# Half-tile drain and store granularity: semaphore counts for accumulation, drain and store, and the order of waits at the start of a chunk

A Trainium2 kernel in raw Bass, reviewed for correctness before it was run.

## The reference

~~~python
import numpy as np
import jax
import jax.numpy as jnp
def _softmax(x, axis=-1):
    return jax.nn.softmax(x, axis=axis)
def _gelu(x):
    return jax.nn.gelu(x, approximate=True)
def _silu(x):
    return jax.nn.silu(x)
def _sigmoid(x):
    return jax.nn.sigmoid(x)
def _layernorm(x, axis=-1, eps=1e-05):
    m = jnp.mean(x, axis=axis, keepdims=True)
    v = jnp.var(x, axis=axis, keepdims=True)
    return (x - m) / jnp.sqrt(v + eps)
def _scatter_add(tgt, idx, src, axis=0):
    return tgt.at[idx].add(src)
def _segment_sum(src, seg, n):
    return jax.ops.segment_sum(src, seg, n)
kernel_name = 'mk_cond_resid_d1_seqx_r4_2a48d8'
def setup_inputs(seed: int=0):
    np.random.seed(seed)
    _w = jnp.asarray
    def _rec_inputs():
        import jax
        import jax.numpy as jnp
        _rk = jax.random.key(seed)
        x = -0.000125 + 0.9999 * jax.random.normal(jax.random.fold_in(_rk, 1), (8, 256, 1024), jnp.float32)
        _lenS = 256 - jax.random.randint(jax.random.fold_in(_rk, 7), (8,), 0, max(1, 256 // 4) + 1, jnp.int32)
        _lenS2 = 256 - jax.random.randint(jax.random.fold_in(_rk, 8), (8,), 0, max(1, 256 // 4) + 1, jnp.int32)
        itok_B_0_23 = jax.random.randint(jax.random.fold_in(_rk, 11), (8,), 0, 24, jnp.int32)
        return (x, itok_B_0_23)
    x, itok_B_0_23 = _rec_inputs()
    def _L0_cond_setup():
        import jax, jax.numpy as jnp
        import numpy as np
        R = 16
        ALPHA = 32
        SCALING = ALPHA / R
        SLOTS = 32
        IN_F = 1024
        OUT_F = 1024
        B, T = (8, 256)
        key = jax.random.key(seed)
        k1, k2, k3, k4, k5, k6 = jax.random.split(key, 6)
        x = jax.random.normal(k1, (B, T, IN_F), dtype=jnp.float32)
        adapter_mapping = jax.random.randint(k2, (B,), 0, SLOTS, dtype=jnp.int32)
        W = jax.random.normal(k3, (OUT_F, IN_F), dtype=jnp.float32) * 0.02
        b = jax.random.normal(k4, (OUT_F,), dtype=jnp.float32) * 0.02
        lora_As = jax.random.normal(k5, (SLOTS, IN_F, R), dtype=jnp.float32) * 0.02
        lora_Bs = jax.random.normal(k6, (SLOTS, R, OUT_F), dtype=jnp.float32) * 0.02
        return {'x': x, 'adapter_mapping': adapter_mapping, 'W': W, 'b': b, 'lora_As': lora_As, 'lora_Bs': lora_Bs}
    _L0_cond_all = _L0_cond_setup()
    _L0_cond_in = {k: v for k, v in _L0_cond_all.items() if k in ('W', 'b', 'lora_As', 'lora_Bs')}
    del _L0_cond_all
    return {'x': x, 'itok_B_0_23': itok_B_0_23, 'L0_cond_W': _L0_cond_in['W'], 'L0_cond_b': _L0_cond_in['b'], 'L0_cond_lora_As': _L0_cond_in['lora_As'], 'L0_cond_lora_Bs': _L0_cond_in['lora_Bs']}
def reference(x, itok_B_0_23, L0_cond_W, L0_cond_b, L0_cond_lora_As, L0_cond_lora_Bs):
    import jax
    import jax.numpy as jnp
    def _L0_cond_ref(x, adapter_mapping, W, b, lora_As, lora_Bs):
        import jax, jax.numpy as jnp
        import numpy as np
        R = 16
        ALPHA = 32
        SCALING = ALPHA / R
        SLOTS = 32
        IN_F = 1024
        OUT_F = 1024
        B, T = (8, 256)
        base_out = jnp.einsum('bti,oi->bto', x, W) + b
        A = lora_As[adapter_mapping]
        Bm = lora_Bs[adapter_mapping]
        lora_h = jnp.einsum('bti,bir->btr', x, A)
        lora_out = jnp.einsum('btr,bro->bto', lora_h, Bm)
        return base_out + lora_out * SCALING
    x = x + _L0_cond_ref(x, itok_B_0_23, L0_cond_W, L0_cond_b, L0_cond_lora_As, L0_cond_lora_Bs)
    return x
_drawn_inputs = setup_inputs
def setup_inputs(seed=0):
    import zlib
    import numpy as np
    out = dict(_drawn_inputs(seed))
    spreads = {}
    factors = {'L0_cond_b': 3.577}
    for name, (base, spread) in spreads.items():
        noise = np.random.default_rng([zlib.crc32(name.encode()), seed]).standard_normal(out[name].shape)
        drawn = base * np.exp(spread * noise) if base else spread * noise
        out[name] = jnp.asarray(drawn.astype(out[name].dtype))
    for name, factor in factors.items():
        out[name] = (out[name] * factor).astype(out[name].dtype)
    return out
~~~

## The kernel before

This version passed the check below.

~~~python
from contextlib import ExitStack
import concourse.bass as bass
import numpy as np
from concourse import mybir
from concourse.alu_op_type import AluOpType as ALU
F32 = mybir.dt.float32
F32R = mybir.dt.float32r
BF16 = mybir.dt.bfloat16
I32 = mybir.dt.int32
U32 = mybir.dt.uint32
ACT = mybir.ActivationFunctionType
P = 128
BATCH, T, D = 8, 256, 1024
SLOTS, R = 32, 16
SCALING = 32 / R
TILES = D // P
HALF = TILES // 2
N = 512
ROWS = N // T
CHUNKS = BATCH * T // N
Q = 32
PAIR = 2
BANK = [0, 1, 2, 3, 4, 5, 6, 4]
WARM, WARM_N = 18, 256
GRANT = TILES
def lora_linear_kernel(nc, x, idx, w, bias, lora_a, lora_b, out):
    with ExitStack() as ctx:
        def sb(name, shape, dt=F32):
            return ctx.enter_context(nc.sbuf_tensor(name, shape, dt))
        def sem(name):
            return ctx.enter_context(nc.semaphore(name))
        x_sb = sb("x_sb", [P, 2, TILES, N])
        x_hi = sb("x_hi", [P, 2, TILES, N], F32R)
        x_lo = sb("x_lo", [P, 2, TILES, N], F32R)
        w_raw = x_sb[:, 1, :, :]
        w_hi = sb("w_hi", [P, TILES, D], F32R)
        w_lo = sb("w_lo", [P, TILES, D], F32R)
        bias_sb = sb("bias_sb", [P, TILES])
        a_raw = sb("a_raw", [P, ROWS, TILES * R])
        a_cols = sb("a_cols", [P, ROWS, TILES, P], F32R)
        b_raw = sb("b_raw", [P, ROWS, D])
        b_rows = sb("b_rows", [P, 2, ROWS, D], F32R)
        hs = sb("hs", [P, N], F32R)
        warm = sb("warm", [P, WARM_N], BF16)
        idx_sb = sb("idx_sb", [P, BATCH], I32)
        lane = sb("lane", [P, 1], I32)
        lane_r = sb("lane_r", [P, 1], I32)
        a_at = sb("a_at", [P, BATCH], U32)
        b_at = sb("b_at", [P, BATCH], U32)
        acc = [ctx.enter_context(nc.psum_tensor(f"acc{n}", [P, N], F32)) for n in range(7)]
        h = ctx.enter_context(nc.psum_tensor("h", [P, N], F32))
        x0_loaded = [sem(f"x0_loaded{k}") for k in range(TILES)]
        x_loaded = sem("x_loaded")
        w_loaded = [sem(f"w_loaded{k}") for k in range(TILES)]
        bias_loaded = sem("bias_loaded")
        idx_loaded = sem("idx_loaded")
        warm_made = sem("warm_made")
        lane_made = sem("lane_made")
        lane_r_made = sem("lane_r_made")
        at_made = sem("at_made")
        a_gathered = [sem(f"a_gathered{row}") for row in range(ROWS)]
        b_gathered = [sem(f"b_gathered{row}") for row in range(ROWS)]
        w_hi_done = sem("w_hi_done")
        w_lo_done = sem("w_lo_done")
        x_hi_done = sem("x_hi_done")
        x_lo_done = sem("x_lo_done")
        a_hi_done = sem("a_hi_done")
        a_lo_done = sem("a_lo_done")
        b_hi_done = sem("b_hi_done")
        b_lo_done = sem("b_lo_done")
        h_done = sem("h_done")
        hs_hi_done = sem("hs_hi_done")
        hs_lo_done = sem("hs_lo_done")
        acc_done = sem("acc_done")
        drained = sem("drained")
        stored = sem("stored")
        def a_part(row, part):
            return a_cols[:, row, :, :].rearrange("p k (q s r) -> p k q s r", q=4, s=PAIR)[:, :, :, part, :]
        def a_source(row):
            return a_raw[:, row, :].rearrange("p (k a r) -> p k a r", k=TILES, a=1).to_broadcast([P, TILES, 4, R])
        def w_piece(tile, half, k):
            return tile[:, k, half * HALF * P:(half + 1) * HALF * P]
        block = ctx.enter_context(nc.Block())
        @block.sync
        def _(sp):
            for k in range(TILES):
                sp.dma_start(x_sb[:, 0, k, :], x[0, :, k * N:(k + 1) * N]).then_inc(x0_loaded[k], 16)
                sp.dma_start(w_raw[:, k, :], w[0, k]).then_inc(w_loaded[k], 16)
                if k == 0:
                    sp.dma_start(idx_sb[:], idx.to_broadcast([P, BATCH])).then_inc(idx_loaded, 16)
                    sp.dma_start(bias_sb[:], bias).then_inc(bias_loaded, 16)
            for k in range(TILES):
                sp.wait_ge(w_hi_done, k + 1)
                sp.wait_ge(w_lo_done, k + 1)
                sp.dma_start(w_raw[:, k, :], w[1, k]).then_inc(w_loaded[k], 16)
            sp.wait_ge(w_hi_done, 2 * TILES)
            sp.wait_ge(w_lo_done, 2 * TILES)
            sp.dma_start(x_sb[:, 1, :, :], x[1]).then_inc(x_loaded, 16)
            def store(c, buf):
                for j in range(TILES):
                    sp.wait_ge(drained, c * TILES + (GRANT + j + 1))
                    sp.dma_start(out[bass.ds(c, 1), :, j * N:(j + 1) * N], x_sb[:, bass.ds(buf, 1), j, :]
                                 ).then_inc(stored, 16)
            with sp.Fori(0, 2) as c:
                sp.wait_ge(x_loaded, (c + 1) * 16)
                store(c, c)
                sp.wait_ge(stored, (c + 1) * (16 * TILES))
                sp.dma_start(x_sb[:, bass.ds(c, 1), :, :], x[bass.ds(c + 2, 1)]).then_inc(x_loaded, 16)
            with sp.Fori(2, CHUNKS) as c:
                store(c, c - 2)
            sp.wait_ge(stored, CHUNKS * TILES * 16)
        @block.gpsimd
        def _(pool):
            nc.gpsimd.iota(lane[:], [[0, 1]], base=0, channel_multiplier=1).then_inc(lane_made, 1)
            def gather(c):
                if c >= 1:
                    pool.wait_ge(a_hi_done, c * ROWS)
                    pool.wait_ge(a_lo_done, c * ROWS)
                    pool.wait_ge(b_hi_done, c * ROWS)
                    pool.wait_ge(b_lo_done, c * ROWS)
                for raw, rows, at, gathered in ((a_raw, lora_a, a_at, a_gathered), (b_raw, lora_b, b_at, b_gathered)):
                    for row in range(ROWS):
                        b = c * ROWS + row
                        pool.indirect_dma_start(raw[:, row, :], None, rows,
                                                bass.IndirectOffsetOnAxis(ap=at[:, b:b + 1], axis=0)
                                                ).then_inc(gathered[row], 16)
            pool.wait_ge(at_made, 2)
            gather(0)
            for c in range(CHUNKS):
                for row in range(ROWS):
                    pool.wait_ge(a_gathered[row], 16 * (c + 1))
                    pool.wait_ge(b_gathered[row], 16 * (c + 1))
                if c >= 1:
                    pool.wait_ge(x_lo_done, c * TILES)
                    pool.wait_ge(x_loaded, 16 * c)
                    if c >= 2:
                        pool.wait_ge(acc_done, (c - 1) * TILES)
                    for k in range(TILES):
                        pool.wait_ge(x_hi_done, c * TILES + k + 1)
                        nc.gpsimd.tensor_tensor(x_lo[:, c % 2, k, :], x_sb[:, c % 2, k, :],
                                                x_hi[:, c % 2, k, :].bitcast(F32), ALU.subtract
                                                ).then_inc(x_lo_done, 1)
                for row in range(ROWS):
                    b = c * ROWS + row
                    pool.wait_ge(a_hi_done, b + 1)
                    nc.gpsimd.tensor_tensor(a_part(row, 1), a_source(row), a_part(row, 0).bitcast(F32),
                                            ALU.subtract).then_inc(a_lo_done, 1)
                for row in range(ROWS):
                    b = c * ROWS + row
                    if row == 0:
                        pool.wait_ge(a_lo_done, (c + 1) * ROWS)
                    pool.wait_ge(b_hi_done, b + 1)
                    nc.gpsimd.tensor_tensor(b_rows[2 * Q:, c % 2, row, :], b_raw[2 * Q:, row, :],
                                            b_rows[2 * Q:, c % 2, row, :].bitcast(F32), ALU.subtract
                                            ).then_inc(b_lo_done, 1)
                if c + 1 < CHUNKS:
                    gather(c + 1)
        @block.scalar
        def _(act):
            def x_high(buf, k):
                nc.scalar.activation(x_hi[:, buf, k, :], x_sb[:, buf, k, :],
                                     ACT.Copy).then_inc(x_hi_done, 1)
            def a_high(c):
                for row in range(ROWS):
                    act.wait_ge(a_gathered[row], (c + 1) * 16)
                    nc.scalar.activation(a_part(row, 0), a_source(row), ACT.Copy).then_inc(a_hi_done, 1)
            for k in range(TILES):
                act.wait_ge(x0_loaded[k], 16)
                x_high(0, k)
            a_high(0)
            act.wait_ge(w_hi_done, TILES)
            for k in range(TILES):
                act.wait_ge(w_loaded[k], 32)
                nc.scalar.activation(w_piece(w_hi, 1, k), w_raw[:, k, :], ACT.Copy).then_inc(w_hi_done, 1)
            def b_high(c, buf):
                for row in range(ROWS):
                    act.wait_ge(b_gathered[row], (c + 1) * 16)
                    nc.scalar.activation(b_rows[:, buf, row, :], b_raw[:, row, :], ACT.Copy
                                         ).then_inc(b_hi_done, 1)
            def hs_high(c):
                act.wait_ge(h_done, c + 1)
                nc.scalar.activation(hs[:], h[:], ACT.Copy, scale=SCALING).then_inc(hs_hi_done, 1)
            b_high(0, 0)
            hs_high(0)
            with act.Fori(1, CHUNKS) as c:
                buf = bass.ds(act.snap(c & 1), 1)
                act.wait_ge(x_loaded, c * 16)
                for k in range(TILES):
                    x_high(buf, k)
                a_high(c)
                b_high(c, buf)
                hs_high(c)
        @block.vector
        def _(dve):
            nc.vector.memset(warm[:], 0.0).then_inc(warm_made, 1)
            dve.sem_inc(drained, GRANT)
            def rows_to_gather():
                dve.wait_ge(lane_made, 1)
                nc.vector.tensor_single_scalar(lane_r[:], lane[:], R - 1, op=ALU.bitwise_and).then_inc(lane_r_made, 1)
                dve.wait_ge(idx_loaded, 16)
                nc.vector.tensor_scalar(a_at[:], idx_sb[:], float(P), lane[:, 0:1], ALU.mult, ALU.add
                                        ).then_inc(at_made, 1)
                dve.wait_ge(lane_r_made, 1)
                nc.vector.tensor_scalar(b_at[:], idx_sb[:], float(R), lane_r[:, 0:1], ALU.mult, ALU.add
                                        ).then_inc(at_made, 1)
            def w_low(half, k):
                dve.wait_ge(w_loaded[k], 16 * (half + 1))
                dve.wait_ge(w_hi_done, half * TILES + k + 1)
                nc.vector.tensor_tensor(w_piece(w_lo, half, k), w_raw[:, k, :],
                                        w_piece(w_hi, half, k).bitcast(F32), ALU.subtract).then_inc(w_lo_done, 1)
            for k in range(TILES):
                dve.wait_ge(w_loaded[k], 16)
                nc.vector.tensor_copy(w_piece(w_hi, 0, k), w_raw[:, k, :]).then_inc(w_hi_done, 1)
                dve.wait_ge(x0_loaded[k], 16)
                dve.wait_ge(x_hi_done, k + 1)
                nc.vector.tensor_tensor(x_lo[:, 0, k, :], x_sb[:, 0, k, :], x_hi[:, 0, k, :].bitcast(F32),
                                        ALU.subtract).then_inc(x_lo_done, 1)
                if k == 0:
                    rows_to_gather()
                w_low(0, k)
            for k in range(TILES):
                w_low(1, k)
            dve.wait_ge(bias_loaded, 16)
            def finish(c, buf):
                dve.wait_ge(h_done, c + 1)
                dve.wait_ge(hs_hi_done, c + 1)
                for q in (1, 3):
                    rows = slice(q * Q, (q + 1) * Q)
                    nc.vector.scalar_tensor_tensor(out=hs[rows, :], in0=h[rows, :], scalar=SCALING,
                                                   in1=hs[rows, :].bitcast(F32), op0=ALU.mult,
                                                   op1=ALU.subtract).then_inc(hs_lo_done, 1)
                for j in range(TILES):
                    dve.wait_ge(acc_done, c * TILES + j + 1)
                    tile = x_sb[:, buf, j, :]
                    nc.vector.scalar_tensor_tensor(out=tile, in0=acc[BANK[j]][:], scalar=bias_sb[:, j:j + 1],
                                                   in1=tile, op0=ALU.add, op1=ALU.add).then_inc(drained, 1)
            with dve.Fori(0, CHUNKS, 2) as c:
                finish(c, 0)
                finish(c + 1, 1)
        @block.tensor
        def _(pe):
            def take_bank(c, j):
                before = {4: 0, 7: 5}.get(j, j + 1 - TILES)
                pe.wait_ge(drained, c * TILES + GRANT + before)
            def product(j, k, w_part, x_part, buf, start=False):
                nc.tensor.matmul(acc[BANK[j]][:], w_part[:, k, j * P:(j + 1) * P], x_part[:, buf, k, :],
                                 start=start, stop=False)
            def low_rank(buf, j):
                for row in range(ROWS):
                    tokens = slice(row * T, (row + 1) * T)
                    last = nc.tensor.matmul(acc[BANK[j]][:, tokens], b_rows[:, buf, row, j * P:(j + 1) * P],
                                            hs[:, tokens], start=False, stop=(row == ROWS - 1))
                last.then_inc(acc_done, 1)
            def chunk(c, buf):
                for k in range(TILES):
                    pe.wait_ge(w_hi_done, k + 1)
                    pe.wait_ge(x_hi_done, c * TILES + k + 1)
                    for j in range(HALF):
                        if k == 0:
                            take_bank(c, j)
                        product(j, k, w_hi, x_hi, buf, start=(k == 0))
                    pe.wait_ge(x_lo_done, c * TILES + k + 1)
                    for j in range(HALF):
                        product(j, k, w_hi, x_lo, buf)
                    pe.wait_ge(w_lo_done, k + 1)
                    for j in range(HALF):
                        product(j, k, w_lo, x_hi, buf)
                for row in range(ROWS):
                    tokens = slice(row * T, (row + 1) * T)
                    pe.wait_ge(a_hi_done, c * ROWS + row + 1)
                    pe.wait_ge(a_lo_done, c * ROWS + row + 1)
                    for k in range(TILES):
                        nc.tensor.matmul(h[:, tokens], a_cols[:, row, k, :], x_hi[:, buf, k, tokens],
                                         start=(k == 0), stop=False)
                        last = nc.tensor.matmul(h[:, tokens], a_cols[:, row, k, :], x_lo[:, buf, k, tokens],
                                                start=False, stop=(k == TILES - 1))
                last.then_inc(h_done, 1)
                for j in range(HALF, TILES):
                    take_bank(c, j)
                    for k in range(TILES):
                        if j == HALF:
                            pe.wait_ge(w_hi_done, TILES + k + 1)
                            pe.wait_ge(w_lo_done, TILES + k + 1)
                        product(j, k, w_hi, x_hi, buf, start=(k == 0))
                        product(j, k, w_hi, x_lo, buf)
                        product(j, k, w_lo, x_hi, buf)
                    if j == HALF:
                        pe.wait_ge(hs_lo_done, c * 2 + 2)
                        pe.wait_ge(b_hi_done, (c + 1) * ROWS)
                        pe.wait_ge(b_lo_done, (c + 1) * ROWS)
                        for first in range(HALF):
                            low_rank(buf, first)
                    low_rank(buf, j)
            pe.wait_ge(warm_made, 1)
            for _ in range(WARM):
                nc.tensor.matmul(h[:, 0:WARM_N], warm[:, 0:P], warm[:], start=True, stop=True)
            with pe.Fori(0, CHUNKS, 2) as c:
                chunk(c, 0)
                chunk(c + 1, 1)
def build(nc, arrays, shapes):
    dts = {"f": F32, "i": I32}
    args = [nc.dram_tensor(name, a.shape, dts[a.dtype.kind], kind="ExternalInput").ap()
            for name, a in arrays.items()]
    out = nc.dram_tensor("out", shapes["out"], F32, kind="ExternalOutput").ap()
    lora_linear_kernel(nc, *args, out)
def kernel(x, itok_B_0_23, L0_cond_W, L0_cond_b, L0_cond_lora_As, L0_cond_lora_Bs):
    import concourse.bacc as bacc
    from concourse.bass_utils import run_bass_kernel_spmd
    x, idx, w, bias, lora_a, lora_b = (
        np.asarray(a) for a in (x, itok_B_0_23, L0_cond_W, L0_cond_b, L0_cond_lora_As, L0_cond_lora_Bs))
    arrays = {
        "x": np.ascontiguousarray(x.reshape(CHUNKS, N, P, TILES).transpose(0, 2, 3, 1)
                                  ).reshape(CHUNKS, P, TILES * N),
        "idx": np.ascontiguousarray(idx.reshape(1, BATCH)),
        "w": np.ascontiguousarray(w.reshape(P, 2, HALF, P, TILES).transpose(1, 4, 3, 2, 0)
                                  ).reshape(2, TILES, P, HALF * P),
        "bias": np.ascontiguousarray(bias.reshape(P, TILES)),
        "lora_a": np.ascontiguousarray(lora_a).reshape(SLOTS * P, TILES * R),
        "lora_b": np.ascontiguousarray(lora_b.reshape(SLOTS * R, P, TILES).transpose(0, 2, 1)
                                       ).reshape(SLOTS * R, D),
    }
    nc = bacc.Bacc("TRN2", target_bir_lowering=False, num_devices=1)
    build(nc, arrays, {"out": (CHUNKS, P, TILES * N)})
    r = run_bass_kernel_spmd(nc, [arrays], core_ids=[0])
    got = r.results[0]["out"].reshape(CHUNKS, P, TILES, N).transpose(0, 3, 1, 2)
    return np.ascontiguousarray(got).reshape(BATCH, T, D)
~~~

## The change

The change shortens the tail after each output tile by handing work on per batch row (256 tokens) instead of per 512-token tile. Each low-rank matmul now signals `acc_done`, VectorE adds bias and residual one row at a time, and the last tile of each chunk is stored in two halves, so drain and store start earlier. All counts on `acc_done`, `drained` and `stored` are rescaled by `ROWS` or `STORES`. The bank waits are also hoisted to the top of the chunk, and one warm-up matmul is dropped.

~~~diff
--- before.py
+++ after.py
@@ -18,11 +18,12 @@
 N = 512
 ROWS = N // T
 CHUNKS = BATCH * T // N
 Q = 32
+STORES = TILES - 1 + ROWS
 PAIR = 2
 BANK = [0, 1, 2, 3, 4, 5, 6, 4]
-WARM, WARM_N = 18, 256
+WARM, WARM_N = 17, 256
 GRANT = TILES
 def lora_linear_kernel(nc, x, idx, w, bias, lora_a, lora_b, out):
     with ExitStack() as ctx:
         def sb(name, shape, dt=F32):
@@ -97,19 +98,22 @@
             sp.wait_ge(w_lo_done, 2 * TILES)
             sp.dma_start(x_sb[:, 1, :, :], x[1]).then_inc(x_loaded, 16)
             def store(c, buf):
                 for j in range(TILES):
-                    sp.wait_ge(drained, c * TILES + (GRANT + j + 1))
-                    sp.dma_start(out[bass.ds(c, 1), :, j * N:(j + 1) * N], x_sb[:, bass.ds(buf, 1), j, :]
-                                 ).then_inc(stored, 16)
+                    for part in range(ROWS) if j == TILES - 1 else [None]:
+                        tokens = slice(0, N) if part is None else slice(part * T, (part + 1) * T)
+                        rows_there = ROWS if part is None else part + 1
+                        sp.wait_ge(drained, (c * TILES + (GRANT + j)) * ROWS + rows_there)
+                        sp.dma_start(out[bass.ds(c, 1), :, j * N + tokens.start:j * N + tokens.stop],
+                                     x_sb[:, bass.ds(buf, 1), j, tokens]).then_inc(stored, 16)
             with sp.Fori(0, 2) as c:
                 sp.wait_ge(x_loaded, (c + 1) * 16)
                 store(c, c)
-                sp.wait_ge(stored, (c + 1) * (16 * TILES))
+                sp.wait_ge(stored, (c + 1) * (16 * STORES))
                 sp.dma_start(x_sb[:, bass.ds(c, 1), :, :], x[bass.ds(c + 2, 1)]).then_inc(x_loaded, 16)
             with sp.Fori(2, CHUNKS) as c:
                 store(c, c - 2)
-            sp.wait_ge(stored, CHUNKS * TILES * 16)
+            sp.wait_ge(stored, CHUNKS * STORES * 16)
         @block.gpsimd
         def _(pool):
             nc.gpsimd.iota(lane[:], [[0, 1]], base=0, channel_multiplier=1).then_inc(lane_made, 1)
             def gather(c):
@@ -133,9 +137,9 @@
                 if c >= 1:
                     pool.wait_ge(x_lo_done, c * TILES)
                     pool.wait_ge(x_loaded, 16 * c)
                     if c >= 2:
-                        pool.wait_ge(acc_done, (c - 1) * TILES)
+                        pool.wait_ge(acc_done, (c - 1) * TILES * ROWS)
                     for k in range(TILES):
                         pool.wait_ge(x_hi_done, c * TILES + k + 1)
                         nc.gpsimd.tensor_tensor(x_lo[:, c % 2, k, :], x_sb[:, c % 2, k, :],
                                                 x_hi[:, c % 2, k, :].bitcast(F32), ALU.subtract
@@ -192,9 +196,9 @@
                 hs_high(c)
         @block.vector
         def _(dve):
             nc.vector.memset(warm[:], 0.0).then_inc(warm_made, 1)
-            dve.sem_inc(drained, GRANT)
+            dve.sem_inc(drained, GRANT * ROWS)
             def rows_to_gather():
                 dve.wait_ge(lane_made, 1)
                 nc.vector.tensor_single_scalar(lane_r[:], lane[:], R - 1, op=ALU.bitwise_and).then_inc(lane_r_made, 1)
                 dve.wait_ge(idx_loaded, 16)
@@ -229,36 +233,38 @@
                     nc.vector.scalar_tensor_tensor(out=hs[rows, :], in0=h[rows, :], scalar=SCALING,
                                                    in1=hs[rows, :].bitcast(F32), op0=ALU.mult,
                                                    op1=ALU.subtract).then_inc(hs_lo_done, 1)
                 for j in range(TILES):
-                    dve.wait_ge(acc_done, c * TILES + j + 1)
-                    tile = x_sb[:, buf, j, :]
-                    nc.vector.scalar_tensor_tensor(out=tile, in0=acc[BANK[j]][:], scalar=bias_sb[:, j:j + 1],
-                                                   in1=tile, op0=ALU.add, op1=ALU.add).then_inc(drained, 1)
+                    for row in range(ROWS):
+                        dve.wait_ge(acc_done, (c * TILES + j) * ROWS + row + 1)
+                        tokens = slice(row * T, (row + 1) * T)
+                        tile = x_sb[:, buf, j, tokens]
+                        nc.vector.scalar_tensor_tensor(out=tile, in0=acc[BANK[j]][:, tokens],
+                                                       scalar=bias_sb[:, j:j + 1], in1=tile, op0=ALU.add,
+                                                       op1=ALU.add).then_inc(drained, 1)
             with dve.Fori(0, CHUNKS, 2) as c:
                 finish(c, 0)
                 finish(c + 1, 1)
         @block.tensor
         def _(pe):
             def take_bank(c, j):
                 before = {4: 0, 7: 5}.get(j, j + 1 - TILES)
-                pe.wait_ge(drained, c * TILES + GRANT + before)
+                pe.wait_ge(drained, (c * TILES + (GRANT + before)) * ROWS)
             def product(j, k, w_part, x_part, buf, start=False):
                 nc.tensor.matmul(acc[BANK[j]][:], w_part[:, k, j * P:(j + 1) * P], x_part[:, buf, k, :],
                                  start=start, stop=False)
             def low_rank(buf, j):
                 for row in range(ROWS):
                     tokens = slice(row * T, (row + 1) * T)
-                    last = nc.tensor.matmul(acc[BANK[j]][:, tokens], b_rows[:, buf, row, j * P:(j + 1) * P],
-                                            hs[:, tokens], start=False, stop=(row == ROWS - 1))
-                last.then_inc(acc_done, 1)
+                    nc.tensor.matmul(acc[BANK[j]][:, tokens], b_rows[:, buf, row, j * P:(j + 1) * P],
+                                     hs[:, tokens], start=False, stop=(row == ROWS - 1)).then_inc(acc_done, 1)
             def chunk(c, buf):
+                for j in range(HALF):
+                    take_bank(c, j)
                 for k in range(TILES):
+                    pe.wait_ge(x_hi_done, c * TILES + k + 1)
                     pe.wait_ge(w_hi_done, k + 1)
-                    pe.wait_ge(x_hi_done, c * TILES + k + 1)
                     for j in range(HALF):
-                        if k == 0:
-                            take_bank(c, j)
                         product(j, k, w_hi, x_hi, buf, start=(k == 0))
                     pe.wait_ge(x_lo_done, c * TILES + k + 1)
                     for j in range(HALF):
                         product(j, k, w_hi, x_lo, buf)
~~~

## The check

The check is the build for the chip, then a run in the instruction-level simulator with its race detector on. The run must end, and the outputs must be finite and agree with the reference within bounds. The ways it can end:

A. it passes
B. a data race: two accesses to the same memory (SBUF, PSUM or DRAM) that nothing orders, a PSUM bank conflict among them
C. a semaphore race: a wait that different increments can meet, or an increment or clear that is not ordered with a wait and can change what the wait sees
D. deadlock or hang: instructions wait on each other for ever, whether the build finds the cycle, the simulator stops, or the run times out
E. NaN or inf turns up in an output or on the way
F. wrong values: finite, but they differ from the reference by more than the check allows
G. a read of memory that was never written or still holds another tile's data, or an access out of bounds
H. the build refuses the kernel: no space, an operand or instruction that the hardware rules do not allow, or a check of the builder such as low-precision accumulation
I. the chip stops the program with an error

## The review, before the run

**PSUM accumulators (highest risk).** Each `acc[n]` is `[P, 512]` F32, or 2 KiB per partition, which is exactly one bank. Before the change, `last.then_inc(acc_done, 1)` fired after both rows, so VectorE entered a bank only when TensorE had left it.

Now the row 0 matmul carries its own `.then_inc(acc_done, 1)`, and row 1 follows into the same bank at columns 256:512. VectorE waits for `(c * TILES + j) * ROWS + row + 1`. For c=0, j=5, row=0 that is 11, which the row 0 matmul alone satisfies. It then reads `acc[BANK[j]][:, tokens]` at columns 0:256.

Nothing orders that read against TensorE's row 1 write. PE does not wait on `drained` between the rows, and VectorE's wait does not cover row 1. The bytes are disjoint, but the bank and all four quadrants are shared. The Trainium skill's page "PSUM — Partial Sum Buffer" says a TensorE write and a VectorE access to one bank and quadrant at once collide even at disjoint columns, and that guarding must be by bank and quadrant.

The overlap is likely in practice. At j = 5, 6 and 7 VectorE has normally drained the earlier tiles and sits on this wait, while PE goes straight on to row 1. The pattern repeats for each of 8 tiles in 4 chunks. The row 0 read also precedes the `stop=True` matmul; the hardware allows a synchronised partial read, so this alone is not a fault on the chip.

**Values in row 0.** All 24 products for the tile precede `low_rank` in PE order, so columns 0:256 are final when row 0 completes. Numerics are unchanged.

**`acc_done` counts.** There are two increments per tile and 16 per chunk, issued in tile order 0..7, which matches VectorE. GpSimd waits for `(c - 1) * TILES * ROWS`, so at c=2 it waits for 16, all of chunk 0. That is correct for reuse of `x_lo`.

**`drained` counts.** The grant is 16, plus 16 per chunk.
- `take_bank(c, 0)` waits for `(8c+1)*2`, so tile 0 of chunk c-1 is fully drained.
- j=4 waits for `(8c+8)*2`, so tile 7, the previous user of bank 4, is done.
- j=7 waits for `(8c+13)*2`, so tile 4 of this chunk is done.
- In chunk 0 the first-half waits are 2, 4, 6 and 8, all covered by the grant.

Each reuse across tiles waits for both halves. Only the two rows within one tile are unguarded.

**Hoisted waits.** `take_bank` for j=0..3 depends only on the previous chunk's `low_rank`, already issued by PE. There is no cycle. Swapping the `x_hi_done` and `w_hi_done` waits is harmless.

**Stores.** For j<7 the wait is `(8c+8+j)*2+2`, so both halves are drained. For j=7 it is +1 and then +2. `STORES` = 9 matches 7 whole-tile stores plus 2 half-tile stores. The waits on `stored` are 144, 288 and finally 576, each the total issued so far, so no intermediate value is trusted. The half slices on both sides hold 128×256 elements and keep the old dimension order.

**Reuse of `x_sb`.** Reload of x waits for all nine stores of the chunk. VectorE's in-place write follows `acc_done`, which follows every `x_hi_done` and `x_lo_done` wait on PE. This is safe.

**Operand rules.** `scalar_tensor_tensor` has one PSUM input, one SBUF input and a pointer scalar, as before. Nothing new is read unwritten, and `WARM` at 17 affects only timing.

The place that deserves least trust is `low_rank`'s per-row increment paired with VectorE's per-row drain of the same bank. If the detector compares only bytes, the version passes; if it follows banks, it fails there.

Chances: A 0.33, B 0.58, C 0.02, D 0.02, E 0.005, F 0.015, G 0.01, H 0.01, I 0.01.

Forecast: B.

## The result

The version failed with a data race.

~~~text
PsumBankConflict: PSUM bank conflict (core 0): DVE READ(acc0) and the earlier PE WRITE(acc0) both use PSUM bank 0, partitions 0-31, and nothing orders them: the earlier instruction is PE instruction #171 and engine DVE is only synchronized with PE instructions through #170. Two engines may not access one 2048-byte PSUM bank within the same 32-partition quadrant at the same time, reads included and whether or not their bytes overlap (here partitions 0-127 on PE and 0-127 on DVE): the bank is one single-ported RAM per partition and the hardware does not arbitrate. On trn2 the NEFF runs to completion and NRT reports TRAINIUM_NC_ERROR_TYPE_PSUM_COLLISION (NRT_EXEC_COMPLETED_WITH_ERR, code 1004), a colliding read can return corrupted data and a colliding Activation or DVE write is mostly dropped; measured for every pairing of a PE write, an Activation read or write and a DVE read or write in one block, clean across quadrants and across banks. Order the two with a semaphore wait, or put them on different banks. (neuron-cc's scheduler fences such pairs, in a pass concourse does not run; Tile serializes the accesses to each PSUM bank.)
Prior Instruction I-1362 :  PE Matmult out=[dt.float32@acc0_set+256:[[512, 128], [1, 256]]] in=[dt.float32r@hs_set+256:[[512, 128], [1, 256]], dt.float32r@b_rows_set+1024:[[4096, 128], [1, 128]]] start_tensor_calc=False stop_tensor_calc=True tile_size=(128, 128) tile_position=(0, 0)  update:S[acc_done]++1
Current Instruction I-893 : DVE TensorScalarPtr wait:S[acc_done]>=R[DVE_tmp_890] out=[dt.float32@x_sb_set:[[8192, 128], [1, 256]]] in=[dt.float32@acc0_set:[[512, 128], [1, 256]], dt.float32@bias_sb_set:[[8, 128], [1, 1]], dt.float32@x_sb_set:[[8192, 128], [1, 256]]] op0=AluOpType.add reverse0=False op1=AluOpType.add reverse1=False apply_transpose=False is_tensor_scalar_addr=False is_scalar_tensor_tensor=True is_tensor_tensor_scan=False negate_second_output=False  update:S[drained]++1
~~~

## The repair

A later version passed the same check. Against the failing version:

~~~diff
--- before.py
+++ after.py
@@ -19,7 +19,6 @@
 ROWS = N // T
 CHUNKS = BATCH * T // N
 Q = 32
-STORES = TILES - 1 + ROWS
 PAIR = 2
 BANK = [0, 1, 2, 3, 4, 5, 6, 4]
 WARM, WARM_N = 17, 256
@@ -99,20 +98,17 @@
             sp.dma_start(x_sb[:, 1, :, :], x[1]).then_inc(x_loaded, 16)
             def store(c, buf):
                 for j in range(TILES):
-                    for part in range(ROWS) if j == TILES - 1 else [None]:
-                        tokens = slice(0, N) if part is None else slice(part * T, (part + 1) * T)
-                        rows_there = ROWS if part is None else part + 1
-                        sp.wait_ge(drained, (c * TILES + (GRANT + j)) * ROWS + rows_there)
-                        sp.dma_start(out[bass.ds(c, 1), :, j * N + tokens.start:j * N + tokens.stop],
-                                     x_sb[:, bass.ds(buf, 1), j, tokens]).then_inc(stored, 16)
+                    sp.wait_ge(drained, c * TILES + (GRANT + j + 1))
+                    sp.dma_start(out[bass.ds(c, 1), :, j * N:(j + 1) * N], x_sb[:, bass.ds(buf, 1), j, :]
+                                 ).then_inc(stored, 16)
             with sp.Fori(0, 2) as c:
                 sp.wait_ge(x_loaded, (c + 1) * 16)
                 store(c, c)
-                sp.wait_ge(stored, (c + 1) * (16 * STORES))
+                sp.wait_ge(stored, (c + 1) * (16 * TILES))
                 sp.dma_start(x_sb[:, bass.ds(c, 1), :, :], x[bass.ds(c + 2, 1)]).then_inc(x_loaded, 16)
             with sp.Fori(2, CHUNKS) as c:
                 store(c, c - 2)
-            sp.wait_ge(stored, CHUNKS * STORES * 16)
+            sp.wait_ge(stored, CHUNKS * TILES * 16)
         @block.gpsimd
         def _(pool):
             nc.gpsimd.iota(lane[:], [[0, 1]], base=0, channel_multiplier=1).then_inc(lane_made, 1)
@@ -138,7 +134,7 @@
                     pool.wait_ge(x_lo_done, c * TILES)
                     pool.wait_ge(x_loaded, 16 * c)
                     if c >= 2:
-                        pool.wait_ge(acc_done, (c - 1) * TILES * ROWS)
+                        pool.wait_ge(acc_done, (c - 1) * TILES)
                     for k in range(TILES):
                         pool.wait_ge(x_hi_done, c * TILES + k + 1)
                         nc.gpsimd.tensor_tensor(x_lo[:, c % 2, k, :], x_sb[:, c % 2, k, :],
@@ -197,7 +193,7 @@
         @block.vector
         def _(dve):
             nc.vector.memset(warm[:], 0.0).then_inc(warm_made, 1)
-            dve.sem_inc(drained, GRANT * ROWS)
+            dve.sem_inc(drained, GRANT)
             def rows_to_gather():
                 dve.wait_ge(lane_made, 1)
                 nc.vector.tensor_single_scalar(lane_r[:], lane[:], R - 1, op=ALU.bitwise_and).then_inc(lane_r_made, 1)
@@ -234,13 +230,10 @@
                                                    in1=hs[rows, :].bitcast(F32), op0=ALU.mult,
                                                    op1=ALU.subtract).then_inc(hs_lo_done, 1)
                 for j in range(TILES):
-                    for row in range(ROWS):
-                        dve.wait_ge(acc_done, (c * TILES + j) * ROWS + row + 1)
-                        tokens = slice(row * T, (row + 1) * T)
-                        tile = x_sb[:, buf, j, tokens]
-                        nc.vector.scalar_tensor_tensor(out=tile, in0=acc[BANK[j]][:, tokens],
-                                                       scalar=bias_sb[:, j:j + 1], in1=tile, op0=ALU.add,
-                                                       op1=ALU.add).then_inc(drained, 1)
+                    dve.wait_ge(acc_done, c * TILES + j + 1)
+                    tile = x_sb[:, buf, j, :]
+                    nc.vector.scalar_tensor_tensor(out=tile, in0=acc[BANK[j]][:], scalar=bias_sb[:, j:j + 1],
+                                                   in1=tile, op0=ALU.add, op1=ALU.add).then_inc(drained, 1)
             with dve.Fori(0, CHUNKS, 2) as c:
                 finish(c, 0)
                 finish(c + 1, 1)
@@ -248,15 +241,16 @@
         def _(pe):
             def take_bank(c, j):
                 before = {4: 0, 7: 5}.get(j, j + 1 - TILES)
-                pe.wait_ge(drained, (c * TILES + (GRANT + before)) * ROWS)
+                pe.wait_ge(drained, c * TILES + GRANT + before)
             def product(j, k, w_part, x_part, buf, start=False):
                 nc.tensor.matmul(acc[BANK[j]][:], w_part[:, k, j * P:(j + 1) * P], x_part[:, buf, k, :],
                                  start=start, stop=False)
             def low_rank(buf, j):
                 for row in range(ROWS):
                     tokens = slice(row * T, (row + 1) * T)
-                    nc.tensor.matmul(acc[BANK[j]][:, tokens], b_rows[:, buf, row, j * P:(j + 1) * P],
-                                     hs[:, tokens], start=False, stop=(row == ROWS - 1)).then_inc(acc_done, 1)
+                    last = nc.tensor.matmul(acc[BANK[j]][:, tokens], b_rows[:, buf, row, j * P:(j + 1) * P],
+                                            hs[:, tokens], start=False, stop=(row == ROWS - 1))
+                last.then_inc(acc_done, 1)
             def chunk(c, buf):
                 for j in range(HALF):
                     take_bank(c, j)
~~~

## Which parts matter

Each of these was run through the same check:

- the repair without its part at lines 22 to 22 (from `STORES = TILES - 1 + ROWS`) of the failing version: passed the check
- only the part of the repair at lines 141 to 200 (from `pool.wait_ge(acc_done, (c - 1) * TILES * ROWS)`) of the failing version: deadlocked ("DeadlockException: Deadlock detected! / simulate(): machine quiescent with 7 timeline(s) still parked — deadlock: /   core 0 I-1315: parked on SemWait { wait: SyncWait { sync_type: semaphore, id: 139, ant_name: Some("drained"), wait_mode: sem_ge_reg, wait_value: None, wait_reg: Some("PE_tmp_1311") }, receive_overhead_ns: 12 }")
- only the part of the repair at lines 251 to 259 (from `pe.wait_ge(drained, (c * TILES + (GRANT + before)) * ROWS)`) of the failing version: failed with a data race ("PsumBankConflict: PSUM bank conflict (core 0): PE WRITE(acc0) and the earlier DVE READ(acc0) both use PSUM bank 0, partitions 0-31, and nothing orders them: the earlier instruction is DVE instruction #40 and engine PE is only synchronized with DVE instructions through #38. Two engines may not access one 2048-byte PSUM bank within the same 32-partition quadrant at the same time, reads included and whether or not their bytes overlap (here partitions 0-127 on DVE and 0-127 on PE): the bank is one single-ported RAM per partition and the hardware does not arb")
- the repair without its part at lines 141 to 200 (from `pool.wait_ge(acc_done, (c - 1) * TILES * ROWS)`) of the failing version: failed with a data race ("RaceCondition: Single-core race (core 0) / WRITE(x_sb) without proper synchronization with prior op READ(x_sb) that updates stored to 16, but this WRITE only waited on stored >= 0. The prior op is SDMA packets on HWDGE queue of SP (qSPDynamicHW) engines 0,1,2,3,4,5,6,7,8,9,10,11,12,13,14,15 (#27 on engine 0). / Prior Instruction I-122 :  SP DMACopy out=[dt.float32@out_set:R[SP_tmp_114][[4096, 128], [1, 512]], R64[SP_bcreg1_lo:SP_bcreg1_hi]] in=[dt.float32@x_sb_set:R[SP_tmp_120][[8192, 128], [1, 512]], R64[SP_bcreg1_lo:SP_bcreg1_hi]] queue=qSPDynamicHW mo")
- the repair without its part at lines 237 to 243 (from `for row in range(ROWS):`) of the failing version: failed with a data race ("RaceCondition: Single-core race (core 0) / READ(x_sb) without proper synchronization with prior op WRITE(x_sb) which is DVE instruction #40, but this READ is only synchronized with DVE instructions through #39. The current op is SDMA packets on HWDGE queue of SP (qSPDynamicHW) engines 0,1,2,3,4,5,6,7,8,9,10,11,12,13,14,15 (#27 on engine 0). / Prior Instruction I-805 : DVE TensorScalarPtr wait:S[acc_done]>=R[DVE_tmp_802] out=[dt.float32@x_sb_set+256:[[8192, 128], [1, 256]]] in=[dt.float32@acc0_set+256:[[512, 128], [1, 256]], dt.float32@bias_sb_set:[[8, 12")
- the repair without its part at lines 251 to 259 (from `pe.wait_ge(drained, (c * TILES + (GRANT + before)) * ROWS)`) of the failing version: deadlocked ("DeadlockException: Deadlock detected! / simulate(): machine quiescent with 7 timeline(s) still parked — deadlock: /   core 0 I-1099: parked on SemWait { wait: SyncWait { sync_type: semaphore, id: 139, ant_name: Some("drained"), wait_mode: sem_ge_reg, wait_value: None, wait_reg: Some("PE_tmp_1095") }, receive_overhead_ns: 12 }")

## Why

**The fault.** Two lines make it together. In `low_rank`, each row's matmul now carries its own `.then_inc(acc_done, 1)`. In `finish`, VectorE waits with `dve.wait_ge(acc_done, (c * TILES + j) * ROWS + row + 1)` and then reads `acc[BANK[j]][:, tokens]`. For row 0 the row 0 matmul alone meets that wait. TensorE goes straight on to row 1, which writes columns 256:512 of the same 2 KiB bank on all partitions. No wait orders that write against VectorE's read of columns 0:256.

**The trip.** The operands name buffer 0, tile 0: the write is `acc0_set+256` from `b_rows_set+1024`, and the read is `acc0_set` into `x_sb_set`, so row 1 against row 0. Counting PE matmuls up to `low_rank(buf, 0)` in chunk 0:

- 17 warm-up
- 8·3·4 = 96 first-half products
- 2·8·2 = 32 for `h`
- 8·3 = 24 for j=4

That makes 169, so row 0 is #170 and row 1 is #171. The message says exactly this: VectorE is synchronized through #170 and the earlier instruction is #171. The wait value is 1.

**What cures it.** `low_rank` again increments once, on `last`, after both rows. `finish` waits for `c * TILES + j + 1` and drains the whole tile. Every read of the bank is then ordered behind both writes, so this is a cure and not a silencing.

The run with only the part at 251–259 supports this. Both half drains of tile 0 go by, and the first report is another conflict. Counting VectorE's instructions (1 + 24 + 3 + 8, then two for `hs`) makes tile 0's halves #39 and #40. #40 waits for `acc_done` 2, which follows all of chunk 0's writes to acc0, so the reported PE write belongs to a later chunk. `take_bank(1, 0)` wants 9 there, and the unrepaired grant of 16 already meets it.

**Lines that keep the units equal.** The remaining waits must move with the drain.

- Grant 8 with scaled `take_bank` deadlocks (only 141–200, or the repair without 251–259). PE stands at `take_bank(0, 4)`, which wants 16; j=0..3 want at most 8. The first `low_rank` comes later in PE's code. VectorE's first drain needs that `low_rank`'s `acc_done`, and PE needs VectorE's `drained`.
- Grant 16 with unscaled stores (repair without 141–200) meets all of chunk 0's waits, 9 to 16, before any drain. A store then reads `x_sb` with nothing ordering it before a later write. The printed message is cut before the writer; VectorE's in-place drain is the likely one.
- Per-row drains with per-tile stores (repair without 237–243) let tile 0's store pass at 9, after #39, with nothing ordering its read after #40's write of the second half.

**Not involved.** Keeping the `STORES` constant passed. The hoisted `take_bank` calls, the swapped waits and `WARM` at 17 remain in the version that passed.

**Not settled.** The store part was never run alone. Both deadlocked runs stop before any `low_rank`, so they say nothing about the bank. A smaller repair, not run, would keep half-tile drains and stores but make both rows wait for `(c * TILES + j + 1) * ROWS`.

## On a chip

It can do harm on a chip: by the tool message and the Trainium skill's page "PSUM — Partial Sum Buffer", a TensorE write and a VectorE access to one bank and quadrant at once collide even on disjoint columns, the run ends with status 1004, and the read can return wrong data. Whether the two overlap in time in this kernel was not measured, but the code leaves nothing to prevent it.

## The review in hindsight

The forecast was right. The deciding step was "Nothing orders that read against TensorE's row 1 write", followed by "The bytes are disjoint, but the bank and all four quadrants are shared". Sizing the accumulator as one whole bank, and judging by bank instead of by columns, is what showed the fault in a change whose counts all agree.

One emphasis was too narrow. The review said that the pattern repeats for each of the 8 tiles, but it singled out "j = 5, 6 and 7" for the likely overlap, and the run reported tile 0 of chunk 0. The code shows why: VectorE has finished its two `hs` instructions and waits for `acc_done` 1, while PE issues `for first in range(HALF): low_rank(buf, first)` back to back. Tile 0 is therefore as exposed as the later ones and comes first.

The 0.33 for passing rested on "If the detector compares only bytes". The check's entry B, which names "a PSUM bank conflict among them", already pointed to banks; the message states that overlap of bytes does not matter.

## What to carry to other kernels

When a handoff from TensorE to VectorE is split finer than a PSUM bank, check order by bank and 32-partition quadrant, not by columns: a semaphore on the first half does not cover a second matmul into the same bank. Matching increment and wait totals do not show this. When the grain of a shared counter changes, move its initial grant and every wait on it together; the partial repairs above deadlocked or raced when only some of them moved.
